# A change to a kernel

A Trainium2 kernel in raw Bass. Each change is traced through the code before it is run; then its result is given, and at the end why.

## The inputs

From the reference program:

~~~python
kernel_name = 'mk_gnn_resnorm_d4_gnn_r8_0a070f'
~~~

The reference program's inputs, by name, type and shape:

~~~text
x: float32 [1024, 512]
src: int32 [16384]
dst: int32 [16384]
L0_gnn_W: float32 [512, 512]
L0_gnn_b: float32 [512]
L0_gnn_diffusion_weights: float32 [4]
L1_gnn_W: float32 [512, 512]
L1_gnn_b: float32 [512]
L2_gnn_wc: float32 [512, 512]
L2_gnn_wn: float32 [512, 512]
L2_gnn_bias: float32 [512]
L3_gnn_Ws: float32 [8, 512, 64]
L3_gnn_Wb: float32 [8, 64]
L3_gnn_a_w: float32 [8, 128]
L3_gnn_a_b: float32 [8]
~~~

## The kernel

This version passes the check below. Parts that the changes do not touch are left out, as marked.

~~~python
from contextlib import ExitStack
import concourse.bass as bass
from concourse import mybir
from concourse.alu_op_type import AluOpType as ALU
F32 = mybir.dt.float32
F16 = mybir.dt.float16
BF16 = mybir.dt.bfloat16
I32 = mybir.dt.int32
ACT = mybir.ActivationFunctionType
AX = mybir.AxisListType.X
P = 128
N = 1024
D = 512
E = 16384
NT = N // P
KT = D // P
HALF = 512
H = 8
DH = D // H
STEPS = 3
EPS = 1e-5
SLOPE = 0.2
GROUP = 256
NG = E // GROUP
NC = GROUP // P
QC = 4
NQ = E // (QC * P)
WIN0 = 10
KEYS = NT * (NQ - 1 + WIN0)
RING = 5
LOOK = 3
H_FROM = 4
H_TO = 31
ZERO_ACT = 6
CAST_COLS = ((0, 256), (256, 512), (512, 1024))
CT_BANKS = (0, 1, 5)
WINDOW_BANKS = (0, 1, 6, 7)
WSCALE = 64.0
ASCALE = 1.0 / 32
EXACT = 2048.0
YW = 2 * (DH + 1)
OS = 9
VMAX, WXMAX = 3.5, 120.0
UMAX = 19.8
LN16 = 2.772588722239781
CA = 3
HT = NT // 2 - 1
VCOL = 32
ORDER = (6, 7, 3, 4, 2, 5, 0, 1)
OUTER = 4
FAR_QUAD = 5
BASE_IN, LO_IN, HI_IN, REL_IN, F_LO_IN, NEG_IN, PLACE_IN, BAD_IN, F_KEY_IN = range(3, 12)
BIG = 2.0 ** 40
HALVES = H // 4
EARLY_UNITS = 4
CZ, AHEAD = 4, 10
COMBINE_AT = (27, 34, 40, 47, 53, 60)
EVICT_AT = {int((k + 1) * 1.65) + 1: EARLY_UNITS + k for k in range(12)}
DENSE_BANK = (6, 7, 0, 1, 2, 3, 4, 5, 6, 7, 0, 1, 6, 7, 0, 1)
DENSE_BEFORE = {8: 0, 9: 1, 10: 2, 11: 3, 12: 8, 13: 9, 14: 10, 15: 11}
EARLY = EARLY_UNITS
LAST_BANKS = ((0, 3), (3, 6), (6, NT))
def window(q):
    return q + WIN0
def build(nc, x, xT, src, dst, W0, b0, dw, W1T, b1, wc, wn, b2, W3, W3T, b3, b3T, aw, ab, out):
    with ExitStack() as ctx:
        def sb(name, shape, dt):
            return ctx.enter_context(nc.sbuf_tensor(name, shape, dt))
        def sem(name):
            return ctx.enter_context(nc.semaphore(name))
        ps = ctx.enter_context(nc.psum_tensor("ps", [P, NT, HALF], F32))
        c32 = sb("c32", [P, NT, N], F32)
        cst = sb("cst", [P, NT, N], F16)
# ... lines 74 to 81 left out
        WS = 4 * 2 * KT * D
# ... lines 83 to 92 left out
        SLOT = {"W0": 0, "W1": 1, "wc": 2, "wn": 3, "W3": 0}
# ... lines 94 to 102 left out
        OW = OS * (DH + 1)
# ... lines 104 to 162 left out
        abT = sb("abT", [P, KT, VCOL + H], F32)
        wa = sb("wa", [P, 2, KT, VCOL + H], F16)
        wbc = sb("wbc", [P, KT], F32)
        wba = sb("wba", [P, KT, H], F32)
        one = sb("one", [P, 1], F32)
        abc = sb("abc", [H, 1], F32)
        crow = sb("crow", [H, 3], F32)
# ... lines 170 to 177 left out
        abb = sb("abb", [P, H], F32)
        crowb = sb("crowb", [P, H], F32)
        u_rows = nc.dram_tensor("u_rows", (H, N), F32).ap()
# ... lines 181 to 195 left out
        T, EX, PR = (tep[:, 2 * i:2 * i + 2, :] for i in range(3))
# ... lines 197 to 199 left out
            def __missing__(self, name):
                self[name] = sem(name)
                return self[name]
        S = Semaphores()
        def settle(pool):
            pool.wait_ge(S["const_ready"], 12)
        def by_chunk(t):
            return t.rearrange("p (c g) -> p g c", c=NC)
        def chunks(t, q):
            return t.rearrange("p g c -> p (g c)")[:, QC * q:QC * q + QC]
        def spread(t, q, n):
            return chunks(t, q).unsqueeze(1).broadcast_to([P, n, QC])
        def lo_by_act(q):
            return q > 1 and q % 3 != 1
        def h_bank(t):
            return 2 + t % 4
        def h_parts(q):
            n = NT * KT
            return range((q - H_FROM) * n // (H_TO - H_FROM), (q + 1 - H_FROM) * n // (H_TO - H_FROM)) if H_FROM <= q < H_TO else ()
        def chunk_of(t):
            return next(i for i, (c0, c1) in enumerate(CAST_COLS) if c0 <= t * P < c1)
        def h_quad(t):
            return min(q for q in range(NQ) if KT * t + KT - 1 in h_parts(q))
        def flag(engine, i):
            return engine.value_load(flags[0:1, i:i + 1], min_val=0, max_val=1) > 0
        def bank16(t):
            return ps[:, t, :].bitcast(F16)
        block = ctx.enter_context(nc.Block())
        @block.sync
        def _(sp):
            sp.dma_start(e_dst, dst.rearrange("(g e) -> g e", e=GROUP)).then_inc(S["edges"], 16)
            sp.dma_start(e_src, src.rearrange("(g e) -> g e", e=GROUP)).then_inc(S["edges"], 16)
            sp.dma_start(first_i[:, 0, :], dst.rearrange("(a g e) -> a g e", a=1, e=GROUP)[:, :, 0],
                         allow_slow_non_contiguous=True).then_inc(S["edges"], 16)
            sp.dma_start(dwb[:], dw.rearrange("(a d) -> a d", a=1).broadcast_to([P, STEPS + 1])).then_inc(S["dw_in"], 16)
            sp.dma_start(w0raw, W0.rearrange("(k p) n -> p k n", p=P)).then_inc(S["w_in0"], 16)
            for half in range(2):
# ... lines 237 to 239 left out
            sp.dma_start(xcur[:], x.rearrange("(t p) d -> p t d", p=P)).then_inc(S["x_in"], 16)
            sp.dma_start(b0w, b0.rearrange("(a d) -> a d", a=1).broadcast_to([P, D])).then_inc(S["small_in"], 16)
            for i, b in enumerate((b1, b2, b3)):
                sp.dma_start(bb[:, i, :], b.rearrange("(a d) -> a d", a=1).broadcast_to([P, D])).then_inc(S["small_in"], 16)
            sp.dma_start(wbc[:], b3T).then_inc(S["small_in"], 16)
            sp.dma_start(abb[:], ab.rearrange("(a h) -> a h", a=1).broadcast_to([P, H])).then_inc(S["small_in"], 16)
            sp.dma_start(abc[:], ab.rearrange("(h a) -> h a", a=1)).then_inc(S["small_in"], 16)
            sp.wait_ge(S["const_ready"], 5)
            step = VCOL + H + 2
# ... lines 249 to 264 left out
            for h in range(2):
                sp.dma_start(uf[:, h], u_rows[h:h + 1].broadcast_to([P, N])).then_inc(S[f"uf_in{h}"], 16)
            for t in range(NT):
                sp.wait_ge(S["out_odd" if t % 2 else "out_even"], t // 2 + 1)
                sp.dma_start(out.rearrange("(t p) d -> t p d", p=P)[t], xcur[:, t, :]).then_inc(S["out_done"], 16)
            sp.wait_ge(S["out_done"], 16 * NT)
        SMALL = 16 * 11
        @block.gpsimd
        def _(pool):
# ... lines 274 to 286 left out
            pool.memset(abT[:], 0.0).then_inc(S["const_ready"], 1)
            pool.memset(one[:], 1.0).then_inc(S["const_ready"], 1)
            pool.wait_ge(S["win_done"], 4)
            pool.tensor_scalar(f_cell, i_hi, float(N), 1.0, ALU.mult, ALU.add).then_inc(S["far_a"], 1)
# ... lines 291 to 306 left out
            def split_lo(n, name, raw):
                pool.wait_ge(S["w_hi"], n)
                pool.tensor_tensor(ws[:, SLOT[name], 1], raw, ws[:, SLOT[name], 0], ALU.subtract).then_inc(S["w_lo"], 1)
            def weighted_bias(pos, t):
                pool.wait_ge(S["acc_r"], pos + 1)
                pool.tensor_tensor(acc[:, t, :], acc[:, t, :], b0w, ALU.add).then_inc(S["acc_b"], 1)
            pool.wait_ge(S["small_in"], SMALL)
            pool.tensor_tensor(wba[:], abT[:, :, 0:H], abT[:, :, VCOL:VCOL + H], ALU.add).then_inc(S["wba_a"], 1)
            pool.wait_ge(S["wba_a"], 1)
            pool.tensor_tensor(wba[:], wba[:], wbc[:].unsqueeze(2).broadcast_to([P, KT, H]), ALU.mult).then_inc(S["wba_in"], 1)
            pool.wait_ge(S["wsum_in"], 1)
            pool.tensor_scalar(b0w, b0w, wsum[:], None, ALU.mult).then_inc(S["bias_in"], 1)
# ... lines 319 to 352 left out
        def _(act):
            def copy(o, i, scale=1.0, **kw):
                return act.activation(o, i, ACT.Copy, scale=scale, **kw)
            act.wait_ge(S["cols"], 3)
            part = c32[:, 0:ZERO_ACT, :].rearrange("p a n -> p (a n)")
            copy(part, zero[:].broadcast_to([P, ZERO_ACT * N])).then_inc(S["c32z"], 1)
            def split_hi(n, name, raw):
                act.wait_ge(S[f"w_in{n}"], 16)
                copy(raw, raw, WSCALE).then_inc(S["w64"], 1)
                act.wait_ge(S["w64"], n)
                copy(ws[:, SLOT[name], 0], raw).then_inc(S["w_hi"], 1)
# ... lines 364 to 369 left out
            def distances(i):
                if i >= 2:
                    act.wait_ge(S["lo_act"], i - 1)
                for c in range(QC):
                    act.activation(square[:, i % 2, c, :], iota_lo[:], ACT.Square,
                                   bias=chunks(nslo[:], mine[i])[:, c:c + 1]).then_inc(S["lo_square"], 1)
            def lo_hots(i):
                q = mine[i]
                act.wait_ge(S["lo_square"], QC * (i + 1))
                if q >= RING:
                    act.wait_ge(S["win_done"], 2 * (q - RING) + 2)
                act.activation(hot_lo[:, q % RING, :], square[:, i % 2].rearrange("p c n -> p (c n)"), ACT.Relu,
                               scale=-1.0, bias=1.0).then_inc(S["lo_act"], 1)
            def h_upper(t):
                act.wait_ge(S["h_done"], t + 1)
                copy(cur[:, 0, 0, t, :], ps[:, h_bank(t), :]).then_inc(S["h_hi"], 1)
                copy(acc[:, t, :], ps[:, h_bank(t), :], dwb[:, 0:1]).then_inc(S["acc0"], 1)
# ... lines 387 to 405 left out
                act.activation(junk[:, k % 2 * D:k % 2 * D + D], w3t[:, k, :], ACT.Square,
                               accum_out=wm[:, 0, k:k + 1]).then_inc(S["norm_in"], 1)
            for t in range(tiles_up, NT):
                h_upper(t)
            act.wait_ge(S["win_free"], NG)
            for c0, c1 in CAST_COLS[0:2]:
                copy(cst[:, 0:CA, c0:c1], c32[:, 0:CA, c0:c1]).then_inc(S["cst_act"], 1)
            c0, c1 = CAST_COLS[2]
            copy(cst[:, 7:NT, c0:c1], c32[:, 7:NT, c0:c1]).then_inc(S["cst_act"], 1)
            for t in range(NT):
                act.wait_ge(S["ct_done"], t + 1)
                copy(cts[:, t, :], bank16(CT_BANKS[t % 3])).then_inc(S["cts_ready"], 1)
                if t == 1:
                    copy(cst[:, 5:7, c0:c1], c32[:, 5:7, c0:c1]).then_inc(S["cst_act"], 1)
            act.wait_ge(S["const_ready"], 12)
            act.wait_ge(S["inv_r"], 1)
            for k in range(1, STEPS):
                for n in (2 * k - 1, 2 * k):
                    split_hi(n, ("W1", "wc", "wn", "W3")[n - 1], stage[:, (n - 1) % 2])
                for pos, t in enumerate(ORDER):
                    act.wait_ge(S["step_done"], (k - 1) * NT + pos + 1)
                    copy(cur[:, k % 2, 0, t, :], ps[:, t, :], invdeg[:, t:t + 1]).then_inc(S["step_hi"], 1)
            def norm(layer, t, i):
                n = t + (layer * NT + 1)
                act.wait_ge(S["moments"], n)
                act.activation(std[:, bass.ds(t, 1)], mv[:, i, 1:2], ACT.Sqrt, bias=epsc[:]).then_inc(S["std_ready"], 1)
                act.wait_ge(S["nmr_ready"], n)
                r, b = rstd[:, bass.ds(t, 1)], nmr[:, bass.ds(t, 1)]
                if layer < 3:
                    act.activation(cur[:, 1, 0, t, :], xcur[:, t, :], ACT.Identity, bias=b, scale=r).then_inc(S["x_hi"], 1)
                act.activation(xcur[:, t, :], xcur[:, t, :], ACT.Identity, bias=b, scale=r).then_inc(S["x_ready"], 1)
            def xT_evict(layer, t, i):
                act.wait_ge(S["xT_done"], t + (layer * NT + 1))
                copy(xTs[:, :, :, bass.ds(t * P, P)].rearrange("p v k n -> p (v k) n"),
                     bank16(i).rearrange("p (a n) -> p a n", n=P)).then_inc(S["xT_in2"], 1)
            def z_hi(layer, t, i):
                act.wait_ge(S["z_done"], t + (layer * NT + 1))
                copy(cur[:, 0, 0, t, :], ps[:, 4 + i, :], 1 / WSCALE).then_inc(S["z_hi"], 1)
            def exps(t, i):
                act.wait_ge(S["uvc_done"], t + 1)
                act.wait_ge(S["y_lo"], t + 1)
                for e, f in enumerate((1.0, SLOPE)):
                    act.activation(yf[:, i, :, e, DH], ps[:, 2 + i, VCOL:VCOL + H], ACT.Exp, scale=f / WSCALE,
                                   bias=ln16[:]).then_inc(S["exp_in"], 1)
            def y_upper(t, i):
                act.wait_ge(S["y_ready3"], t + 1)
                copy(yh[:, t, 0], yf[:, i].rearrange("p h e d -> p h (e d)")).then_inc(S["y_hi"], 1)
            act.activation(std[:, 0:1], epsc[:], ACT.Sqrt).then_inc(S["warm"], 1)
            act.wait_ge(S["warm"], 1)
            for layer in range(3):
                with act.Fori(0, NT // 2 - 2) as r:
                    for i in range(2):
                        norm(layer, r * 2 + i, i)
                norm(layer, NT - 4, 0)
                if layer == 0:
                    act.wait_ge(S["w_lo"], 4)
                    act.wait_ge(S["cnt_row"], 1)
                xT_evict(layer, 0, 0)
                xT_evict(layer, 1, 1)
                norm(layer, NT - 3, 1)
                xT_evict(layer, 2, 0)
                if layer < 2:
                    z_hi(layer, 0, 0)
                norm(layer, NT - 2, 0)
                norm(layer, NT - 1, 1)
                if layer == 2:
                    act.activation(std[:, 0:1], epsc[:], ACT.Exp).then_inc(S["warm"], 1)
                    act.wait_ge(S["warm"], 2)
                    exps(0, 0)
                    y_upper(0, 0)
                    with act.Fori(0, NT // 2 - 2) as r:
                        for i in (1, 0):
                            t = r * 2 + (2 - i)
                            exps(t, i)
                            xT_evict(layer, t + 2, i)
                            y_upper(t, i)
                    exps(NT - 3, 1)
                    xT_evict(layer, NT - 1, 1)
                    y_upper(NT - 3, 1)
                    exps(NT - 2, 0)
# ... lines 486 to 504 left out
            with act.If(flag(act, 2)):
                act.activation(std[:, 0:1], epsc[:], ACT.Sqrt).then_inc(S["warm"], 1)
                for h in range(H):
# ... lines 508 to 514 left out
                    if h + 2 < H:
                        act.wait_ge(S["above_in"], (h + 1) * NT)
                        act.dma_start(uf[:, h % 2], u_rows[h + 2:h + 3].broadcast_to([P, N])).then_inc(S[f"uf_in{h % 2}"], 16)
                act.wait_ge(S["warm"], 3)
                for b, (t0, t1) in enumerate(LAST_BANKS):
# ... lines 520 to 527 left out
                def u_copy(h, q):
                    act.wait_ge(S["u_done"], h + 1)
                    copy(ub[:, q], ps[:, 0:4, :].rearrange("p (v a) n -> p v (a n)", v=2)).then_inc(S["ub_ready"], 1)
                def exps(h, q, j):
                    n = h * NT + j
                    act.wait_ge(S["t_ready"], n + 1)
                    act.wait_ge(S["p_ready"], n + 1)
                    act.activation(EX[:, j % 2, :], T[:, j % 2, :], ACT.Exp,
                                   bias=vc[:, 1, bass.ds(j * H + h, 1)]).then_inc(S["e_ready"], 1)
                def o_evict(h):
                    act.wait_ge(S["p_free"], h * NT + (NT + 2))
                    act.wait_ge(S["back_done"], h + 2)
                    copy(oT, ps[0:DH + 1, 4:6, :].rearrange("p a n -> p (a n)")).then_inc(S["oT_in"], 1)
# ... lines 541 to 557 left out
        def _(pe):
            mm = pe.matmul
            def three(bank, lhs, rhs, start=True, stop=True):
                for k in range(KT):
                    for n in range(3):
                        ins = part(bank, lhs, rhs, k, n, start, stop)
                return ins
            def part(bank, lhs, rhs, k, n, start=True, stop=True):
                a, b = ((0, 0), (0, 1), (1, 0))[n]
                return mm(bank, lhs(k)[a], rhs(k)[b], start=start and k == 0 and n == 0,
                          stop=stop and k == KT - 1 and n == 2)
            def cols(buf, t):
                return lambda k: [buf[:, v, k, bass.ds(t * P, P)] for v in range(2)]
            def weight(name):
                return lambda k: [ws[:, SLOT[name], v, k, :] for v in range(2)]
# ... lines 573 to 583 left out
            def h_part(t, k):
                if k == 0 and t == 2:
                    pe.wait_ge(S["far_in"], 2)
                if k == 0 and t == 4:
                    pe.wait_ge(S["xT_in1"], 16)
                if k == 0 and t >= 4:
                    pe.wait_ge(S["acc0"], t - 3)
                    pe.wait_ge(S["h_lo"], t - 3)
                bank = ps[:, h_bank(t), :]
                ins = mm(bank, xT32[:, k, t * P:(t + 1) * P], w0raw[:, k, :], start=k == 0, stop=k == KT - 1)
                if k == KT - 1:
                    ins.then_inc(S["h_done"], 1)
            def quad(q):
                n = NT * window(q)
                r = q % RING
                if lo_by_act(q):
                    pe.wait_ge(S["lo_act"], sum(lo_by_act(i) for i in range(q + 1)))
                else:
                    pe.wait_ge(S["lo_dve"], sum(not lo_by_act(i) for i in range(q + 1)))
                for w in (2 * q, 2 * q + 1):
                    pe.wait_ge(S["key_hot"], w + 1)
                    if w >= len(WINDOW_BANKS):
                        pe.wait_ge(S["win_free"], w - len(WINDOW_BANKS) + 1)
                    for c in (w % 2 * NC, w % 2 * NC + 1):
                        if lo_by_act(q):
                            left = hot_lo[:, r, c * P:(c + 1) * P]
                        else:
                            left = hot_lo[:, r, :].rearrange("p (n c) -> p n c", c=QC)[:, :, c]
                        ins = mm(ps[:, WINDOW_BANKS[w % 4], 0:n], left,
                                 hot_key[:, r, w % 2 * NC * n:(w % 2 + 1) * NC * n].rearrange("p (k c) -> p k c", c=NC)[:, :, c % NC],
                                 start=c % NC == 0, stop=c % NC == NC - 1)
                    ins.then_inc(S["win_done"], 1)
            def far_columns():
                pe.wait_ge(S["idx_far"], 2)
                for c in range(NC):
                    pe.transpose(ps[:, 5, c * NG:(c + 1) * NG], f_far[:, c * P:(c + 1) * P], id32[0:NG, 0:NG])
                pe.transpose(ps[0:1, 4, 0:NG], far_at[0:NG, 0:1], id32[0:NG, 0:NG]).then_inc(S["tr"], 1)
            def attention_columns(ks):
                for k in ks:
                    for j in range(KT):
                        ins = mm(ps[:, 2, k * 64:k * 64 + VCOL + H], w3t[:, j, k * P:(k + 1) * P], abT[:, j, :],
                                 start=j == 0, stop=j == KT - 1)
                return ins
            def attention_bias():
                pe.wait_ge(S["wba_in"], 1)
                pe.wait_ge(S["const_ready"], 6)
                for j in range(KT):
                    mm(ps[0:H, 2, 256:257], wba[:, j, :], one[:], start=j == 0, stop=j == KT - 1)
                for j in range(KT):
                    ins = mm(ps[:, 2, 264:264 + H], one[:].broadcast_to([P, P]), wba[:, j, :],
                             start=j == 0, stop=j == KT - 1)
                return ins
            for q in range(NQ):
                quad(q)
                if q == H_FROM:
                    pe.wait_ge(S["key_in"], 1)
                    pe.wait_ge(S["nslo_in"], 2)
                    pe.wait_ge(S["xT_in0"], 16)
                    pe.wait_ge(S["w_in0"], 16)
                if q == FAR_QUAD:
                    far_columns()
                for n in h_parts(q):
                    h_part(n // KT, n % KT)
            pe.wait_ge(S["w_in5"], 16)
            pe.wait_ge(S["small_in"], SMALL)
            pe.wait_ge(S["h_lo"], 5)
            pe.wait_ge(S["acc0"], 5)
            attention_columns(range(KT))
            pe.wait_ge(S["const_ready"], 12)
            pe.wait_ge(S["far_in"], 2)
            with pe.If(flag(pe, 0)):
                pe.wait_ge(S["win_free"], NG)
                pe.wait_ge(S["far_iota"], NT)
                pe.sem_inc(S["far_free"], 1)
                with pe.Fori(0, NT) as a:
                    for b in range(2):
                        mm(ps[:, b, :], sel[:, H, :], iota_n[0:H, 0:HALF], start=True, stop=False)
                    with pe.Fori(0, NC * NG) as e:
                        n = a * (NC * NG) + e
                        pe.wait_ge(S["far_hot"], n * 2 + 2)
                        for b in range(2):
                            ins = mm(ps[:, b, :], oh_lo, oh_far[:, b * HALF:(b + 1) * HALF], start=False, stop=False)
                        ins.then_inc(S["far_free"], 1)
                    for b in range(2):
                        ins = mm(ps[:, b, :], sel[:, H, :], iota_n[0:H, 0:HALF], start=False, stop=True)
                    ins.then_inc(S["far_done"], 1)
                    pe.wait_ge(S["far_added"], a * 2 + 2)
                pe.wait_ge(S["far_cast"], NT)
            pe.wait_ge(S["win_free"], NG)
            def ct_block(t):
                pe.wait_ge(S["cst_act"], (1, 2, 4)[chunk_of(t)])
                pe.wait_ge(S["cst_dve"], (1, 2, 4)[chunk_of(t)])
                if t >= 3:
                    pe.wait_ge(S["cts_ready"], t - 2)
                for j in range(NT):
                    ins = pe.transpose(bank16(CT_BANKS[t % 3])[:, j * P:(j + 1) * P], cst[:, j, t * P:(t + 1) * P], id16[:])
                ins.then_inc(S["ct_done"], 1)
            ct_block(0)
            ct_block(1)
            attention_bias().then_inc(S["wa_done"], 1)
            pe.wait_ge(S["h_hi"], NT)
            pe.wait_ge(S["acc0"], NT)
            pe.wait_ge(S["h_lo"], NT)
            ct_block(2)
            for j in range(NT):
                pe.wait_ge(S["adj_ready"], j + 1)
                if j + 3 < NT:
                    ct_block(j + 3)
                for t in ORDER[0:OUTER]:
                    for v in range(2):
                        ins = mm(ps[:, t, :], adj[:, j, t * P:(t + 1) * P], cur[:, 0, v, j, :],
                                 start=j == 0 and v == 0, stop=j == NT - 1 and v == 1)
                    if j == NT - 1:
                        ins.then_inc(S["step_done"], 1)
            pe.wait_ge(S["cts_ready"], NT)
            pe.wait_ge(S["wa_lo"], 1)
            pe.wait_ge(S["crow_r"], 2)
            for t in ORDER[OUTER:NT]:
                for j in range(NT):
                    for v in range(2):
                        ins = mm(ps[:, t, :], adj[:, j, t * P:(t + 1) * P], cur[:, 0, v, j, :],
                                 start=j == 0 and v == 0, stop=j == NT - 1 and v == 1)
                ins.then_inc(S["step_done"], 1)
            for pos, t in enumerate(ORDER):
                pe.wait_ge(S["acc_r"], pos + 1)
                for n, j in enumerate(ORDER):
                    if pos == 0:
                        pe.wait_ge(S["step_lo"], n + 1)
                    for v in range(2):
                        ins = mm(ps[:, t, :], adj[:, j, t * P:(t + 1) * P], cur[:, 1, v, j, :],
                                 start=n == 0 and v == 0, stop=n == NT - 1 and v == 1)
                ins.then_inc(S["step_done"], 1)
            def transposes(layer, t, i):
                pe.wait_ge(S["x_lo"], t + (layer * NT + 1))
                for v in range(2):
                    for k in range(KT):
                        a = v * KT + k
                        ins = pe.transpose(bank16(i)[:, a * P:(a + 1) * P], cur[:, 1, v, t, k * P:(k + 1) * P], id16[:])
                ins.then_inc(S["xT_done"], 1)
            def step(t, first):
                for n, j in enumerate(ORDER):
                    if first:
                        pe.wait_ge(S["step_lo"], NT + n + 1)
                    for v in range(2):
                        ins = mm(ps[:, t, :], adj[:, j, bass.ds(t * P, P)], cur[:, 0, v, j, :],
                                 start=n == 0 and v == 0, stop=n == NT - 1 and v == 1)
                ins.then_inc(S["step_done"], 1)
# ... lines 731 to 740 left out
            def per_tile(layer, products, before_last=None):
                pe.wait_ge(S["y_ready"], layer * NT + 6)
                products(0, 0)
                with pe.Fori(0, NT // 2 - 2) as r:
                    for i in (1, 0):
                        t = r * 2 + (2 - i)
                        transposes(layer, t + 1, 1 - i)
                        products(t, i)
                transposes(layer, NT - 2, 0)
                pe.wait_ge(S["xT_in2"], layer * NT + NT - 2)
                transposes(layer, NT - 1, 1)
                products(NT - 3, 1)
                if before_last is not None:
                    before_last()
                products(NT - 2, 0)
            def product(layer, name, bank, done, free, n, t):
                pe.wait_ge(S["xT_in2"], t + (layer * NT + 1))
                pe.wait_ge(S[free], n)
                three(ps[:, bank, :], cols(xTs, t), weight(name)).then_inc(S[done], 1)
            def gather(layer, c16, left, done):
                pe.wait_ge(S["xT_in2"], (layer + 1) * NT)
                pe.wait_ge(S["y_ready"], (layer + 1) * NT)
                def tile(t, parts, first=False):
                    for c in parts:
                        for j in range(NT):
                            if first:
                                pe.wait_ge(S["z_lo"], layer * NT + j + 3)
                            for v in range(2):
                                ins = mm(ps[:, t, :], c[:, j, bass.ds(t * P, P)], cur[:, 0, v, j, :],
                                         start=c is c16 and j == 0 and v == 0,
                                         stop=c is parts[-1] and j == NT - 1 and v == 1)
                    ins.then_inc(S[done], 1)
                def tiles(parts):
                    tile(0, parts, True)
                    with pe.Fori(1, NT - 1) as t:
                        tile(t, parts)
                    transposes(layer + 1, 0, 0)
                    transposes(layer + 1, 1, 1)
                    tile(NT - 1, parts)
                pe.wait_ge(S["big_in"], 1)
                with pe.If(flag(pe, 1)):
                    if layer == 0:
                        pe.wait_ge(S["left_in"], NT)
                        with pe.Fori(0, NT) as t:
                            pe.wait_ge(S["left_t"], t + 1)
                            for j in range(NT):
                                ins = pe.transpose(bank16(7)[:, j * P:(j + 1) * P], c_left[:, j, bass.ds(t * P, P)], id16[:])
                            ins.then_inc(S["left_done"], 1)
                        pe.wait_ge(S["left_t"], NT + 1)
                    tiles((c16, left))
                with pe.Else():
                    tiles((c16,))
            def products1(t, i):
                product(0, "W1", 4 + i, "z_done", "z_lo", t + 1, t)
            per_tile(0, products1)
            products1(NT - 1, 1)
            gather(0, cst, c_left, "gather1_done")
            def products2(t, i):
                product(1, "wc", 2 + i, "alpha_done", "alpha_in", t + 1, t)
                product(1, "wn", 4 + i, "z_done", "z_lo", t + (NT + 1), t)
            per_tile(1, products2)
            products2(NT - 1, 1)
            pe.wait_ge(S["alpha_in"], NT + 2)
            gather(1, cts, ct_left, "gather2_done")
            def products3(t, i):
                product(2, "W3", 4 + i, "wx_done", "wx_in", t + 1, t)
                pe.wait_ge(S["nv_in"], t + 1)
                pe.wait_ge(S["exp_in"], t * 2 + 2)
                three(ps[:, 2 + i, 0:VCOL + H], cols(xTs, t), lambda k: [wa[:, v, k, :] for v in range(2)]).then_inc(S["uvc_done"], 1)
            def scores_rows():
                pe.wait_ge(S["xT_in2"], 3 * NT)
                pe.wait_ge(S["y_ready"], 3 * NT)
                for half in range(2):
                    ins = three(ps[0:VCOL + H, 6 + half, :], lambda k: [wa[:, v, k, :] for v in range(2)],
                                lambda k: [xTs[:, v, k, half * HALF:(half + 1) * HALF] for v in range(2)])
                ins.then_inc(S["uv_done"], 1)
            pe.wait_ge(S["wa_lo"], 1)
            def dense_part(i, j):
                t, half = i // HALVES, i % HALVES
                for v in range(2):
                    ins = mm(ps[:, DENSE_BANK[i], 0:4 * (DH + 1)], cst[:, j, t * P:(t + 1) * P],
                             yh[:, j, v, 4 * half:4 * half + 4, DH + 1:YW],
                             start=j == 0 and v == 0, stop=j == NT - 1 and v == 1)
                if j == NT - 1:
                    ins.then_inc(S["dense_done"], 1)
            def pad(bank):
                mm(ps[:, bank, 2 * YW:3 * YW], sel[:, H, :], sel[:, 0:2, 0:DH + 1], start=True, stop=True)
            per_tile(2, products3)
            products3(NT - 1, 1)
            pad(7)
            for j in range(NT - 1):
                pe.wait_ge(S["y_hi"], j + 1)
                pe.wait_ge(S["y_lo"], j + 3)
                for i in range(EARLY):
                    dense_part(i, j)
                if j == 1:
                    pe.wait_ge(S["uc_in"], NT)
                    pe.wait_ge(S["nv_in"], NT + 2)
                    pe.transpose(ps[0:H * NT, 2, 0:P], uvt[:, 0], id32[:]).then_inc(S["uT_done"], 1)
                    pe.wait_ge(S["lim_in"], 1)
# ... lines 841 to 894 left out
                def u_spread(h):
                    for a in range(4):
                        for v in range(2):
                            ins = mm(ps[:, a, :], sel[:, h, :], us[:, v, a // 2, a % 2 * HALF:(a % 2 + 1) * HALF],
                                     start=v == 0, stop=v == 1)
                    ins.then_inc(S["u_done"], 1)
                def back(h):
                    pe.wait_ge(S["oT_in"], h + 1)
                    pe.wait_ge(S["back_free"], h + 1)
                    for t in range(NT):
                        ins = pe.transpose(ps[:, 6 + t // 4, t % 4 * (DH + 1):(t % 4 + 1) * (DH + 1)],
                                           oT[:, t * P:(t + 1) * P], id32[0:DH + 1, 0:DH + 1])
                    ins.then_inc(S["back_done"], 1)
# ... lines 908 to 926 left out
        def _(dve):
# ... lines 928 to 939 left out
            def link(ins):
                links[0] += 1
                ins.then_inc(S["link"], 1)
                dve.wait_ge(S["link"], links[0])
# ... lines 944 to 946 left out
            ts(top[:], row_i[:, 1:2], -1.0, float(N - WIN0), ALU.mult, ALU.add).then_inc(S["prep"], 1)
            dve.memset(c32[:, ZERO_ACT:NT, :], 0.0).then_inc(S["c32z"], 1)
            dve.wait_ge(S["edges"], 48)
            dve.wait_ge(S["prep"], 2)
# ... lines 951 to 979 left out
            def key_hots(q):
                n = NT * window(q)
                if q >= RING:
                    dve.wait_ge(S["win_done"], 2 * (q - RING) + 2)
                for w in range(2):
                    tt(hot_key[:, q % RING, w * NC * n:(w + 1) * NC * n].rearrange("p (k c) -> p k c", c=NC), iota_rep[:, 0:n, 0:NC],
                       spread(key16[:], q, n)[:, :, w * NC:(w + 1) * NC], ALU.is_equal).then_inc(S["key_hot"], 1)
            def lo_hots(q):
                if q >= RING:
                    dve.wait_ge(S["win_done"], 2 * (q - RING) + 2)
                tt(hot_lo[:, q % RING, :].rearrange("p (n c) -> p n c", c=QC), iota_rep[:, 0:P, :],
                   spread(lo16[:], q, P), ALU.is_equal).then_inc(S["lo_dve"], 1)
            def first_columns(g):
                v = dve.value_load(packed[0:1, g:g + 1], min_val=0, max_val=2 ** 30 - 1)
                return [(v if c == 0 else v >> 10 * c) & 1023 for c in range(3)]
            def add_window(w, first):
                m = window(w // 2)
                dve.wait_ge(S["win_done"], w + 1)
                if w:
                    dve.wait_ge(S["win_free"], w)
                cells = c32[:, :, bass.ds(first.with_bounds(min_val=0, max_val=N - m), m)]
                tt(cells, cells, ps[:, WINDOW_BANKS[w % 4], 0:NT * m].rearrange("p (a w) -> p a w", w=m),
                   ALU.add).then_inc(S["win_free"], 1)
            def h_lower(t):
                dve.wait_ge(S["acc0"], t + 1)
                tt(cur[:, 0, 1, t, :], ps[:, h_bank(t), :], cur[:, 0, 0, t, :], ALU.subtract).then_inc(S["h_lo"], 1)
# ... lines 1006 to 1035 left out
            for c0, c1 in CAST_COLS[0:2]:
                dve.tensor_copy(cst[:, CA:NT, c0:c1], c32[:, CA:NT, c0:c1]).then_inc(S["cst_dve"], 1)
            for t in range(tiles_low, NT):
                h_lower(t)
            dve.wait_ge(S["far_in"], 2)
            with dve.If(flag(dve, 0)):
                dve.wait_ge(S["cst_dve"], 2)
                dve.wait_ge(S["cst_act"], 3)
                for a in range(NT):
# ... lines 1045 to 1048 left out
                CHUNKS = NC * NG
                with dve.Fori(0, NT) as a:
# ... lines 1051 to 1056 left out
                    ts(far, far, -float(N), None, ALU.add).then_inc(S["far_added"], 1)
                    tt(c32[:, a, :], c32[:, a, :], ps[:, 0:2, :].rearrange("p a n -> p (a n)"), ALU.add).then_inc(S["far_added"], 1)
                    dve.wait_ge(S["far_added"], a * 2 + 2)
                for j in range(NT):
                    dve.tensor_copy(cst[:, j, :], c32[:, j, :]).then_inc(S["far_cast"], 1)
                dve.wait_ge(S["far_cast"], NT)
            dve.wait_ge(S["const_ready"], 12)
            c0, c1 = CAST_COLS[2]
            dve.tensor_copy(cst[:, 0:2, c0:c1], c32[:, 0:2, c0:c1]).then_inc(S["cst_dve"], 1)
            for t in range(NT):
                dve.wait_ge(S["cts_ready"], t + 1)
                if t == 0:
                    dve.wait_ge(S["cst_dve"], 3)
                    dve.wait_ge(S["cst_act"], 2)
                elif t == 2:
                    dve.tensor_copy(cst[:, 2:5, c0:c1], c32[:, 2:5, c0:c1]).then_inc(S["cst_dve"], 1)
                    dve.wait_ge(S["cst_dve"], 4)
                elif t == 5:
                    dve.wait_ge(S["cst_act"], 4)
                stt(adj[:, t, :], cst[:, t, :], -1.0, cts[:, t, :], ALU.mult, ALU.is_lt,
                    accum_out=deg[:, t:t + 1]).then_inc(S["adj_sum"], 1)
                dve.wait_ge(S["adj_sum"], t + 1)
                diag = adj[:, t, t * P:(t + 1) * P]
                tt(diag, diag, id16[:], ALU.add).then_inc(S["adj_ready"], 1)
            link(ts(deg[:], deg[:], 1.0, 1.0, ALU.add, ALU.max))
            dve.reciprocal(invdeg[:], deg[:]).then_inc(S["inv_r"], 1)
            dve.wait_ge(S["wa_done"], 1)
            link(ts(abT[:], ps[:, 2, 0:256].rearrange("p (k c) -> p k c", c=64)[:, :, 0:VCOL + H], WSCALE, None, ALU.mult))
            link(dve.tensor_copy(wa[:, 0], abT[:]))
            tt(wa[:, 1], abT[:], wa[:, 0], ALU.subtract).then_inc(S["wa_lo"], 1)
            tt(crow[:, 0:1], ps[0:H, 2, 256:257], abc[:], ALU.add).then_inc(S["crow_r"], 1)
            tt(crowb[:], ps[:, 2, 264:264 + H], abb[:], ALU.add).then_inc(S["crow_r"], 1)
            dve.wait_ge(S["inv_r"], 1)
            dve.wait_ge(S["small_in"], SMALL)
            for k in range(STEPS):
                ts(winv[:, k, :], invdeg[:], dwb[:, k + 1:k + 2], None, ALU.mult).then_inc(S["winv_r"], 1)
            dve.wait_ge(S["winv_r"], STEPS)
            def scales(layer, t, i):
                c = bass.ds(t, 1)
                dve.wait_ge(S["std_ready"], t + (layer * NT + 1))
                dve.reciprocal(rstd[:, c], std[:, c]).then_inc(S["rstd_ready"], 1)
                dve.wait_ge(S["rstd_ready"], t + (layer * NT + 1))
                ts(nmr[:, c], mv[:, i, 0:1], rstd[:, c], -1.0, ALU.mult, ALU.mult).then_inc(S["nmr_ready"], 1)
            def moments(layer, t, i):
                dve.drain()
                dve.bn_stats(st[:, i, :], xcur[:, t, :]).then_inc(S["st_a"], 1)
                dve.drain()
                dve.bn_aggr(mv[:, i, :], st[:, i, :]).then_inc(S["moments"], 1)
            def z_lo(layer, t, i):
                dve.wait_ge(S["z_hi"], t + (layer * NT + 1))
                stt(cur[:, 0, 1, t, :], ps[:, 4 + i, :], 1 / WSCALE, cur[:, 0, 0, t, :],
                    ALU.mult, ALU.subtract).then_inc(S["z_lo"], 1)
            def products_in1(t, i):
                z_lo(0, t, i)
            def products_in2(t, i):
                dve.wait_ge(S["alpha_done"], t + 1)
                dve.wait_ge(S["xb_ready"], t + (NT + 1))
                stt(xcur[:, t, :], ps[:, 2 + i, :], 1 / WSCALE, xcur[:, t, :],
                    ALU.mult, ALU.add).then_inc(S["alpha_in"], 1)
                z_lo(1, t, i)
# ... lines 1117 to 1153 left out
            def total0(t):
                dve.wait_ge(S["step_done"], t + ((STEPS - 1) * NT + 1))
                stt(acc[:, t, :], ps[:, t, :], winv[:, STEPS - 1, bass.ds(t, 1)], acc[:, t, :],
                    ALU.mult, ALU.add).then_inc(S["acc_r"], 1)
                dve.wait_ge(S["acc_r"], t + ((STEPS - 1) * NT + 1))
                stt(xcur[:, t, :], acc[:, t, :], 0.0, xcur[:, t, :], ALU.max, ALU.add).then_inc(S["y_ready"], 1)
            dve.wait_ge(S["x_in"], 16)
            dve.wait_ge(S["cnt_row"], 1)
# ... lines 1162 to 1170 left out
            with dve.If(flag(dve, 1)):
                dve.wait_ge(S["y_ready"], NT)
                with dve.Fori(0, NT) as t:
                    tt(c_left[:, t, :], c32[:, t, :], cst[:, t, :], ALU.subtract).then_inc(S["left_in"], 1)
                with dve.Fori(0, NT) as t:
                    dve.wait_ge(S["left_done"], t + 1)
                    dve.tensor_copy(ct_left[:, t, :], bank16(7)).then_inc(S["left_t"], 1)
            def total1(t):
                dve.wait_ge(S["gather1_done"], t + 1)
                dve.wait_ge(S["xb_ready"], t + 1)
                tt(xcur[:, t, :], ps[:, t, :], xcur[:, t, :], ALU.add).then_inc(S["y_ready"], 1)
            norm_loop(1, total1, products_in2)
            products_in2(1, 1)
# ... lines 1184 to 1187 left out
            def total2(t):
                dve.wait_ge(S["gather2_done"], t + 1)
                stt(xcur[:, t, :], ps[:, t, :], gsc[:, bass.ds(t, 1)], xcur[:, t, :],
                    ALU.mult, ALU.add).then_inc(S["y_ready"], 1)
            norm_loop(2, total2)
            def wx_evict(t, i):
                dve.wait_ge(S["wx_done"], t + 1)
                stt(wx[:, t, :], ps[:, 4 + i, :], 1 / WSCALE, bb[:, 2, :], ALU.mult, ALU.add).then_inc(S["wx_in"], 1)
                dve.wait_ge(S["exp_in"], t * 2 + 6)
                stt(uc[:, :, bass.ds(t, 1)].rearrange("p h a -> p (h a)"), ps[:, 2 + i, 0:H], 1 / WSCALE, crowb[:],
                    ALU.mult, ALU.add).then_inc(S["uc_in"], 1)
                ts(vb[:, t, :], ps[:, 2 + i, VCOL:VCOL + H], BIG / WSCALE, None, ALU.mult).then_inc(S["nv_in"], 1)
            def y_whole(t, i):
                dve.wait_ge(S["wx_in"], t + 3)
                tt(yf[:, i, :, :, 0:DH], wx[:, t, :].rearrange("p (h d) -> p h d", h=H).unsqueeze(2).broadcast_to([P, H, 2, DH]),
                   yf[:, i, :, :, DH:DH + 1].broadcast_to([P, H, 2, DH]), ALU.mult).then_inc(S["y_ready3"], 1)
            def y_lower(t, i):
                dve.wait_ge(S["y_hi"], t + 1)
                tt(yh[:, t, 1], yf[:, i].rearrange("p h e d -> p h (e d)"), yh[:, t, 0],
                   ALU.subtract).then_inc(S["y_lo"], 1)
            uv = ps[:, 6:8, :].rearrange("p a n -> p (a n)")
            dve.memset(qc[:, :, NT:OS], 1.0).then_inc(S["qz"], 1)
            wx_evict(0, 0)
            y_whole(0, 0)
            with dve.Fori(0, NT // 2 - 1) as r:
                for i in (1, 0):
                    t = r * 2 + (2 - i)
                    wx_evict(t, i)
                    y_whole(t, i)
                    y_lower(t - 1, 1 - i)
            wx_evict(NT - 1, 1)
            y_lower(NT - 2, 0)
            dve.wait_ge(S["uc_in"], NT)
            dve.wait_ge(S["nv_in"], NT + 2)
            dve.wait_ge(S["lim_a"], 1)
# ... lines 1223 to 1234 left out
            with dve.If(flag(dve, 2)):
                def mask(h, j):
                    n = h * NT + j
                    if j == 0 and h >= CZ:
                        dve.wait_ge(S["head_done"], h - CZ + 1)
                    dve.wait_ge(S["above_in"], n + 1)
                    tt(cz[h % CZ][:, j, :], above[:, n % AHEAD, :], cst[:, j, :], ALU.min).then_inc(S["cz_ready"], 1)
                def dense_evict(i):
                    dve.wait_ge(S["dense_done"], i + 1)
                    dve.tensor_copy(dense[:, i // 2, i % 2 * 4:i % 2 * 4 + 4, :].rearrange("p h d -> p (h d)"),
                                    ps[:, DENSE_BANK[i], 0:4 * (DH + 1)]).then_inc(S["dense_in"], 1)
                def combine(h):
# ... lines 1247 to 1263 left out
                    part = comb[:, q, 0:NT, 0:DH]
                    tt(part, part, rdf[:, q, 0:NT].unsqueeze(2).broadcast_to([P, NT, DH]), ALU.mult).then_inc(S["att_in"], 1)
                def last_part(b):
                    h, q = H - 1, (H - 1) % 2
# ... lines 1268 to 1285 left out
                def last_norm(b):
                    t0, t1 = LAST_BANKS[b]
                    dve.wait_ge(S["std8"], b + 1)
                    link(dve.reciprocal(rstd[:, t0:t1], std[:, t0:t1]))
                    stt(nmr[:, t0:t1], mv8[:, t0:t1, 0], -1.0, rstd[:, t0:t1], ALU.mult, ALU.mult).then_inc(S["scale8"], 1)
                    dve.wait_ge(S["scale8"], b + 1)
                    for t in range(t0 + (t0 + 1) % 2, t1, 2):
                        ts(xcur[:, t, :], xcur[:, t, :], rstd[:, t:t + 1], nmr[:, t:t + 1], ALU.mult, ALU.add).then_inc(S["out_odd"], 1)
# ... lines 1294 to 1323 left out
            with dve.Else():
# ... lines 1325 to 1328 left out
                dve.wait_ge(S["uv_done"], 1)
                ts(z0, uv[0:H], 1 / WSCALE, crow[:, 0:1], ALU.mult, ALU.add).then_inc(S["uv_in"], 1)
                dve.wait_ge(S["uv_in"], 1)
                glinks = [0]
                def glink(ins):
                    glinks[0] += 1
                    ins.then_inc(S["glink"], 1)
                    dve.wait_ge(S["glink"], glinks[0])
                glink(ts(vrow, uv[VCOL:VCOL + H], 1 / WSCALE, None, ALU.mult))
                glink(dve.tensor_reduce(crow[:, 1:2], vrow, AX, ALU.min))
                ts(wrow, vrow, crow[:, 1:2], 1.0, ALU.subtract, ALU.add).then_inc(S["w_row"], 1)
                dve.wait_ge(S["w_done"], 1)
                wcol = vc[:, 0, :]
                glink(dve.tensor_copy(wcol, ps[:, 0, 0:NT * H]))
                with dve.Fori(0, H) as h:
                    dve.wait_ge(S["most_free"], h + 1)
                    dve.memset(most, 0.0).then_inc(S["most_a"], 1)
                    for j in range(NT):
                        dve.wait_ge(S["most_a"], h * (2 * NT + 1) + (2 * j + 1))
                        ts(seen, c32[:, j, :], 1.0, wcol[:, bass.ds(j * H + h, 1)], ALU.min, ALU.mult).then_inc(S["most_a"], 1)
                        dve.wait_ge(S["most_a"], h * (2 * NT + 1) + (2 * j + 2))
                        tt(most, most, seen, ALU.max).then_inc(S["most_a"], 1)
# ... lines 1351 to 1372 left out
                def scores(h, q, j):
                    if j == 0:
                        dve.wait_ge(S["ub_ready"], h + 1)
                    dve.wait_ge(S["e_ready"], h * NT + (j + 1))
                    stt(T[:, j % 2, :], ub[:, q, 0, :], vc[:, 0, bass.ds(j * H + h, 1)], ub[:, q, 1, :],
                        ALU.add, ALU.max).then_inc(S["t_ready"], 1)
                def weights(h, j):
                    n = h * NT + j
                    dve.wait_ge(S["e_ready"], n + 3)
                    dve.wait_ge(S["p_free"], n + 1)
                    stt(PR[:, j % 2, :], EX[:, j % 2, :], 2.0, c32[:, j, :], ALU.min, ALU.mult).then_inc(S["p_ready"], 1)
                def head_out(h):
                    o = ps[:, 6:8, 0:4 * (DH + 1)].rearrange("p a (b d) -> p a b d", b=4)
                    dve.wait_ge(S["back_done"], h + 3)
                    ts(rden[:], o[:, :, :, DH], 1e-37, None, ALU.max).then_inc(S["rd_r"], 1)
                    dve.wait_ge(S["rd_r"], h * 2 + 1)
                    dve.reciprocal(rden[:], rden[:]).then_inc(S["rd_r"], 1)
                    dve.wait_ge(S["rd_r"], h * 2 + 2)
                    tt(att.rearrange("p (a b) d -> p a b d", a=2), o[:, :, :, 0:DH],
                       rden[:].unsqueeze(3).broadcast_to([P, 2, 4, DH]), ALU.mult).then_inc(S["back_free"], 1)
                    dve.wait_ge(S["back_free"], h + 2)
                    xs = xcur[:, :, bass.ds(h * DH, DH)]
                    tt(xs, xs, att, ALU.add).then_inc(S["att_added"], 1)
# ... lines 1396 to 1421 left out
def kernel(**inputs):
# ... lines 1423 to 1437 left out
    aps = {k: nc.dram_tensor(f"in_{k}", v.shape, mybir.dt.from_np(v.dtype), kind="ExternalInput").ap()
           for k, v in laid.items()}
    out = nc.dram_tensor("out", (N, D), F32, kind="ExternalOutput").ap()
# ... lines 1441 to 1444 left out
~~~

## The check

Each version is built for the chip and then run in the instruction-level simulator with its race detector on. The run must end, and the outputs must be finite and agree with the reference within bounds. A version can fail by a data race, a semaphore race, a deadlock, NaN or inf, wrong values, a read of memory that it has not written, or a refusal by the build. The simulator fills memory that was never written with NaN and refuses most reads of bytes that still belong to an earlier tile. The race detector takes semaphore waits and drains, with what follows from them, as order. Queue order serves between TensorE's matmuls and transposes, except in the row-tile case below; on another engine it does not order a compute instruction's write after an earlier compute instruction's read, whatever the distance. It also counts as data races, when nothing orders them, two engines on one PSUM bank and 32-partition quadrant, reads included; two matmuls from different row tiles of one tiling mode into one bank and quadrant; and two Pool instructions in which different Q7 cores both read or both write the same 16 partitions, the cores being counted from each operand's start partition. A wait on an engine's compute instruction covers its earlier compute instructions. Most reads of SBUF or PSUM bytes last written under another tensor's name are refused, padding included.

## Change 1, to the kernel above

~~~diff
--- before.py
+++ after.py
@@ -415,7 +415,7 @@
             for t in range(NT):
                 act.wait_ge(S["ct_done"], t + 1)
                 copy(cts[:, t, :], bank16(CT_BANKS[t % 3])).then_inc(S["cts_ready"], 1)
-                if t == 1:
+                if t == 2:
                     copy(cst[:, 5:7, c0:c1], c32[:, 5:7, c0:c1]).then_inc(S["cst_act"], 1)
             act.wait_ge(S["const_ready"], 12)
             act.wait_ge(S["inv_r"], 1)
@@ -463,12 +463,13 @@
                 xT_evict(layer, 0, 0)
                 xT_evict(layer, 1, 1)
                 norm(layer, NT - 3, 1)
-                xT_evict(layer, 2, 0)
                 if layer < 2:
+                    xT_evict(layer, 2, 0)
                     z_hi(layer, 0, 0)
                 norm(layer, NT - 2, 0)
                 norm(layer, NT - 1, 1)
                 if layer == 2:
+                    xT_evict(layer, 2, 0)
                     act.activation(std[:, 0:1], epsc[:], ACT.Exp).then_inc(S["warm"], 1)
                     act.wait_ge(S["warm"], 2)
                     exps(0, 0)
@@ -628,11 +629,11 @@
                 pe.wait_ge(S["wba_in"], 1)
                 pe.wait_ge(S["const_ready"], 6)
                 for j in range(KT):
-                    mm(ps[0:H, 2, 256:257], wba[:, j, :], one[:], start=j == 0, stop=j == KT - 1)
+                    mm(ps[0:H, 3, 256:257], wba[:, j, :], one[:], start=j == 0, stop=j == KT - 1)
                 for j in range(KT):
-                    ins = mm(ps[:, 2, 264:264 + H], one[:].broadcast_to([P, P]), wba[:, j, :],
+                    ins = mm(ps[:, 3, 264:264 + H], one[:].broadcast_to([P, P]), wba[:, j, :],
                              start=j == 0, stop=j == KT - 1)
-                return ins
+                ins.then_inc(S["bias_done"], 1)
             for q in range(NQ):
                 quad(q)
                 if q == H_FROM:
@@ -648,7 +649,7 @@
             pe.wait_ge(S["small_in"], SMALL)
             pe.wait_ge(S["h_lo"], 5)
             pe.wait_ge(S["acc0"], 5)
-            attention_columns(range(KT))
+            attention_columns(range(KT)).then_inc(S["wa_done"], 1)
             pe.wait_ge(S["const_ready"], 12)
             pe.wait_ge(S["far_in"], 2)
             with pe.If(flag(pe, 0)):
@@ -680,24 +681,24 @@
                 ins.then_inc(S["ct_done"], 1)
             ct_block(0)
             ct_block(1)
-            attention_bias().then_inc(S["wa_done"], 1)
             pe.wait_ge(S["h_hi"], NT)
             pe.wait_ge(S["acc0"], NT)
             pe.wait_ge(S["h_lo"], NT)
             ct_block(2)
             for j in range(NT):
+                if j == 0:
+                    ct_block(3)
                 pe.wait_ge(S["adj_ready"], j + 1)
-                if j + 3 < NT:
-                    ct_block(j + 3)
                 for t in ORDER[0:OUTER]:
                     for v in range(2):
                         ins = mm(ps[:, t, :], adj[:, j, t * P:(t + 1) * P], cur[:, 0, v, j, :],
                                  start=j == 0 and v == 0, stop=j == NT - 1 and v == 1)
                     if j == NT - 1:
                         ins.then_inc(S["step_done"], 1)
+                if 0 < j < NT - 3:
+                    ct_block(j + 3)
             pe.wait_ge(S["cts_ready"], NT)
             pe.wait_ge(S["wa_lo"], 1)
-            pe.wait_ge(S["crow_r"], 2)
             for t in ORDER[OUTER:NT]:
                 for j in range(NT):
                     for v in range(2):
@@ -804,6 +805,7 @@
             gather(1, cts, ct_left, "gather2_done")
             def products3(t, i):
                 product(2, "W3", 4 + i, "wx_done", "wx_in", t + 1, t)
+                pe.wait_ge(S["crow_r"], 2)
                 pe.wait_ge(S["nv_in"], t + 1)
                 pe.wait_ge(S["exp_in"], t * 2 + 2)
                 three(ps[:, 2 + i, 0:VCOL + H], cols(xTs, t), lambda k: [wa[:, v, k, :] for v in range(2)]).then_inc(S["uvc_done"], 1)
@@ -825,6 +827,8 @@
                     ins.then_inc(S["dense_done"], 1)
             def pad(bank):
                 mm(ps[:, bank, 2 * YW:3 * YW], sel[:, H, :], sel[:, 0:2, 0:DH + 1], start=True, stop=True)
+            pe.wait_ge(S["y_ready"], 2 * NT + 4)
+            attention_bias()
             per_tile(2, products3)
             products3(NT - 1, 1)
             pad(7)
@@ -1069,7 +1073,6 @@
                     dve.wait_ge(S["cst_dve"], 3)
                     dve.wait_ge(S["cst_act"], 2)
                 elif t == 2:
-                    dve.tensor_copy(cst[:, 2:5, c0:c1], c32[:, 2:5, c0:c1]).then_inc(S["cst_dve"], 1)
                     dve.wait_ge(S["cst_dve"], 4)
                 elif t == 5:
                     dve.wait_ge(S["cst_act"], 4)
@@ -1078,14 +1081,15 @@
                 dve.wait_ge(S["adj_sum"], t + 1)
                 diag = adj[:, t, t * P:(t + 1) * P]
                 tt(diag, diag, id16[:], ALU.add).then_inc(S["adj_ready"], 1)
+                if t == 1:
+                    dve.tensor_copy(cst[:, 2:5, c0:c1], c32[:, 2:5, c0:c1]).then_inc(S["cst_dve"], 1)
             link(ts(deg[:], deg[:], 1.0, 1.0, ALU.add, ALU.max))
             dve.reciprocal(invdeg[:], deg[:]).then_inc(S["inv_r"], 1)
             dve.wait_ge(S["wa_done"], 1)
+            dve.wait_ge(S["wba_in"], 1)
             link(ts(abT[:], ps[:, 2, 0:256].rearrange("p (k c) -> p k c", c=64)[:, :, 0:VCOL + H], WSCALE, None, ALU.mult))
             link(dve.tensor_copy(wa[:, 0], abT[:]))
             tt(wa[:, 1], abT[:], wa[:, 0], ALU.subtract).then_inc(S["wa_lo"], 1)
-            tt(crow[:, 0:1], ps[0:H, 2, 256:257], abc[:], ALU.add).then_inc(S["crow_r"], 1)
-            tt(crowb[:], ps[:, 2, 264:264 + H], abb[:], ALU.add).then_inc(S["crow_r"], 1)
             dve.wait_ge(S["inv_r"], 1)
             dve.wait_ge(S["small_in"], SMALL)
             for k in range(STEPS):
@@ -1207,6 +1211,10 @@
                    ALU.subtract).then_inc(S["y_lo"], 1)
             uv = ps[:, 6:8, :].rearrange("p a n -> p (a n)")
             dve.memset(qc[:, :, NT:OS], 1.0).then_inc(S["qz"], 1)
+            dve.wait_ge(S["bias_done"], 1)
+            tt(crow[:, 0:1], ps[0:H, 3, 256:257], abc[:], ALU.add).then_inc(S["crow_r"], 1)
+            tt(crowb[:], ps[:, 3, 264:264 + H], abb[:], ALU.add).then_inc(S["crow_r"], 1)
+            dve.wait_ge(S["crow_r"], 2)
             wx_evict(0, 0)
             y_whole(0, 0)
             with dve.Fori(0, NT // 2 - 1) as r:
~~~

### Trace

1. Hunks in order.
   - ACT `t == 1` becomes `t == 2`: when `cst[:, 5:7, 512:1024]` is cast, `cst_act` 3 to 4.
   - ACT layer tail: for layer 2, `xT_evict(layer, 2, 0)` moves behind `norm(NT-2)` and `norm(NT-1)`; bank 0, `xTs`, `xT_in2`.
   - `attention_bias`: bank 2 becomes bank 3, columns 256 and 264 to 271; new semaphore `bias_done`.
   - `attention_columns(...)` now increments `wa_done`.
   - The bias call leaves its place after `ct_block(1)`. `ct_block(3)` goes before the first `adj_ready` wait, blocks 4 to 7 go after the products of j = 1 to 4, and PE's early `crow_r` wait goes.
   - `products3` gains `crow_r` >= 2.
   - PE waits `y_ready` >= 20 and calls `attention_bias()` before `per_tile(2)`.
   - DVE: the `cst[:, 2:5]` cast moves to the end of t = 1; a wait on `wba_in` appears before the `abT` overwrite; the `crow`/`crowb` adds move to after the `qc` memset.

2. The casts and transposes. Does a `ct_block` meet a count that cannot arrive? `CAST_COLS` gives chunk 0 for t = 0, 1; chunk 1 for t = 2, 3; chunk 2 for t = 4 to 7. Block 3 needs `cst_act` 2, `cst_dve` 2 and `cts_ready` 1, none of which depends on `adj_ready`. Block 4 needs 4, 4 and `cts_ready` 2. `cst_dve` 4 comes after DVE's t = 1, which needs `cts_ready` 2. `cst_act` 4 comes after ACT's t = 2, which needs `ct_done` 3, issued by `ct_block(2)` before the loop. All precede block 4.

3. The j loop by hand. j = 0: block 3, `adj_ready` 1, products, no block after. j = 1: `adj_ready` 2 (blocks 0 and 1), products, block 4. j = 2: `adj_ready` 3 (block 2), block 5. j = 3: block 6. j = 4: `adj_ready` 5, needing `cts_ready` 5 and so block 4, issued after j = 1; then block 7. j = 5 to 7 need blocks 5 to 7, issued after j = 2 to 4. The condition `0 < j < NT - 3` gives j = 1 to 4, so every block is issued once. No cycle.

4. Are `cst` rows read before their cast? DVE t = 2 keeps `dve.wait_ge(S["cst_dve"], 4)`, and the cast precedes it on DVE. Rows 3 and 4 follow. Row 5 waits `cst_act` 4, and row 6 is covered by that. In the far branch, DVE rewrites all of `cst`, and PE waits `far_cast` 8 before block 0; ACT's late cast follows `ct_done`, so that write is ordered.

5. Banks in that loop. Blocks use 0, 1, 5; `ORDER[0:4]` uses 6, 7, 3, 4. Block 3 reuses bank 0 after `cts_ready` 1, block 4 bank 1 after 2, block 5 bank 5 after 3. Disjoint or evicted.

6. Bank 2 after `attention_columns`. Its writes follow `h_lo` 5 and `acc0` 5, which end bank 2's tiles 0 and 4. DVE reads columns 0 to 255 after `wa_done` 1. The next PE writer is output tile 2, the first of `ORDER[4:]`, behind `wa_lo` 1. `wa_lo` follows the linked read of bank 2. With bias no longer in bank 2, dropping the `crow_r` wait leaves no reader there.

7. Does the DVE overwrite of `abT` race with Pool? Pool reads `abT` to form `wba`, increments `wba_a`, then `wba_in`. Formerly the order ran through PE's bias and `wa_done`. Now `dve.wait_ge(S["wba_in"], 1)` supplies it directly, and `wa_done` covers PE's reads of `abT`. Closed. The late bias reads `wba` and `one`, separate `sb` tensors written before `wba_in` and `const_ready` 6, with no printed overwriter.

8. Bank 3 at the new bias place. Gather 1's tile 3 is read by `total2(3)`, which raises `y_ready` to 20. PE waits exactly 2 * 8 + 4 = 20, so the read has ended. DVE then waits `bias_done` 1 and reads columns 256 and 264 to 271. The next bank 3 write is `products3(1, 1)`; every `products3` waits `crow_r` 2 before writing bank 2 + i. Both engines are kept apart on the bank.

9. Accumulation in bank 3. The second group's start clears the first group's bits, as the Trainium skill's PSUM page states, but the first group of KT = 4 matmuls is complete and its data remain. The second group uses other columns. All contract over 128 partitions, so no two row tiles meet. Values stay unscaled, since `wba` came from `abT` before the `WSCALE` overwrite.

10. Does the `crow_r` wait deadlock layer 2? `products3(0, 0)` stops until DVE leaves `norm_loop(2, total2)`. That needs ACT's norms up to tile 7. ACT first needs `xT_evict` 0 and 1: their transposes are in `gather(1)` before its last tile, ahead of the bias. The evict of tile 2 depends on `transposes(2, 2, 0)`, issued after `products(0, 0)`; in its old place it would have blocked `norm(6)`. It now follows `norm(7)`, so ACT finishes the norms first. The body of `norm_loop` is left out; it receives no products function for layer 2, and the printed lines give no wait on the held PE work.

11. Continuing: DVE does the memset, meets `bias_done` (PE issued bias before `products(0, 0)`), raises `crow_r` to 2. PE runs uvc(0), then transposes tile 2; ACT evicts it, then `exps(0, 0)` meets `uvc_done` 1. DVE's `wx_evict(0, 0)` waits `exp_in` 6, raised by that exps. PE's product of t = 1 needs `xT_in2` 18, and t = 2 needs 19, both given before ACT needs `uvc_done` 2. Last trips: PE transposes tile 7 into bank 1 after `xT_in2` 22, whose sixth evict ACT issues inside its Fori. No cycle.

12. Does the late evict endanger bank 0? Tile 4's transposes into bank 0 come after products of t = 2, issued before `transposes(2, 4, 0)` and waiting `xT_in2` 19, so tile 2 was evicted. `crowb` is read by `wx_evict` after DVE's own `crow_r` 2 wait; the `crow` read in the Else branch is later still. `abc` and `abb` are covered by DVE's earlier `small_in` wait. The adds have one PSUM input each, legal on VectorE, written to fp32 SBUF.

13. Semaphores: `wa_done` and `bias_done` each have one increment, `crow_r` two from DVE and waits only at 2. `__missing__` allocates the new one. `attention_bias` returns nothing and its caller uses nothing.

14. Weighing: no fault was found in printed lines. The riskiest new access is the bias write into bank 3, closed before by `pe.wait_ge(S["y_ready"], 2 * NT + 4)` and after by `pe.wait_ge(S["crow_r"], 2)`; the stall that wait adds is relieved by the moved `xT_evict`. The remaining doubt is the left-out `norm_loop` and any left-out early reader of `crow`. The forecast is a pass.

Verdict before the run: it passes the check (chance of passing: 87 in 100).

### Result

The version passed the check.

## Why change 1 passed

A near version failed with a data race:

~~~text
RaceCondition: Single-core race (core 0)
WRITE(abT) without proper synchronization with prior op READ(abT) which is Pool instruction #26, but this WRITE is only synchronized with Pool instructions through #25.
Prior Instruction I-139 :  PL TensorTensor wait:S[small_in]>=176 out=[dt.float32@wba_set:[[32, 128], [1, 32]]] in=[dt.float32@abT_set:[[160, 128], [40, 4], [1, 8]], dt.float32@abT_set+32:[[160, 128], [40, 4], [1, 8]]] op=AluOpType.add  update:S[wba_a]++1
[cut]
~~~

From that version to this one:

~~~diff
--- before.py
+++ after.py
@@ -1087,4 +1087,5 @@
             dve.reciprocal(invdeg[:], deg[:]).then_inc(S["inv_r"], 1)
             dve.wait_ge(S["wa_done"], 1)
+            dve.wait_ge(S["wba_in"], 1)
             link(ts(abT[:], ps[:, 2, 0:256].rearrange("p (k c) -> p k c", c=64)[:, :, 0:VCOL + H], WSCALE, None, ALU.mult))
             link(dve.tensor_copy(wa[:, 0], abT[:]))
~~~

The easiest place to break was DVE's overwrite of `abT` with the scaled columns of bank 2, `link(ts(abT[:], ps[:, 2, 0:256]...`. Pool reads `abT` in `pool.tensor_tensor(wba[:], abT[:, :, 0:H], abT[:, :, VCOL:VCOL + H], ALU.add)`.

Before the change, `wa_done` was raised by the last matmul of `attention_bias`, which first executed `pe.wait_ge(S["wba_in"], 1)`. DVE's wait on `wa_done` therefore covered Pool's read too. The change raises `wa_done` from the last matmul of `attention_columns`, before which PE waits on `small_in` but on nothing that Pool signals after that read. The added `dve.wait_ge(S["wba_in"], 1)` restores the order: Pool's multiply that raises `wba_in` follows a wait on `wba_a`, which the reading add raises.

The near version differs only by lacking this line. Its message names that pair: the WRITE of `abT` against Pool's TensorTensor that outputs `wba`, instruction #26, with the write synchronized only through #25. The rule comes from the check and the message: a write must be ordered after another engine's earlier read by waits.

The bias's new use of bank 3 is bounded by `pe.wait_ge(S["y_ready"], 2 * NT + 4)` before, and by `bias_done` and `crow_r` after. The pass agrees with that; no run isolates those lines.

The trace in hindsight. The forecast was right. Step 7 decided it: it identified Pool's read of `abT`, the lost path through PE's bias and `wa_done`, and the new `wba_in` wait, which is exactly what the near run exposes.

Recounted: `y_ready` 2 * 8 + 4 = 20 for tile 3 of the third round, late `ct_block` calls at j = 1 to 4, `xT_in2` 18, 19 and 22, and `exp_in` 6 for `wx_evict(0, 0)` all match the code.

Step 10 rested partly on the left-out body of `norm_loop`, and step 14 kept open a left-out early reader of `crow`; the pass settles both for the paths that this simulator run executed, and neither for the chip.

To carry over. When a semaphore increment moves to an earlier instruction, list every order that its old position carried through that engine's waits, and check that each later overwrite still waits for readers on third engines, as with `abT` here.
